# A change to a kernel

A Trainium2 kernel in raw Bass. Each change is traced through the code before it is run; then its result is given, and at the end why.

## The inputs

The reference program's inputs, by name, type and shape:

~~~text
x: float32 [4, 1024, 256]
cond_1024: float32 [4, 256]
ctx_1024: float32 [4, 64, 256]
L0_xcond_w_ada: float32 [256, 2304]
L0_xcond_b_ada: float32 [2304]
L0_xcond_w_qkv: float32 [256, 768]
L0_xcond_b_qkv: float32 [768]
L0_xcond_w_so: float32 [256, 256]
L0_xcond_b_so: float32 [256]
L0_xcond_w_q: float32 [256, 256]
L0_xcond_b_q: float32 [256]
L0_xcond_w_kv: float32 [256, 512]
L0_xcond_b_kv: float32 [512]
L0_xcond_w_co: float32 [256, 256]
L0_xcond_b_co: float32 [256]
L0_xcond_w_m1: float32 [256, 2048]
L0_xcond_b_m1: float32 [2048]
L0_xcond_w_m2: float32 [1024, 256]
L0_xcond_b_m2: float32 [256]
L1_xcond_Wq: float32 [256, 256]
L1_xcond_bq: float32 [256]
L1_xcond_Wkv: float32 [256, 512]
L1_xcond_bkv: float32 [512]
L1_xcond_Wp: float32 [256, 256]
L1_xcond_bp: float32 [256]
L1_xcond_Wss_q: float32 [256, 512]
L1_xcond_bss_q: float32 [512]
L1_xcond_Wss_kv: float32 [256, 512]
L1_xcond_bss_kv: float32 [512]
~~~

## The kernel

This version passes the check below. Parts that the changes do not touch are left out, as marked.

~~~python
from contextlib import ExitStack
import concourse.bass as bass
from concourse import mybir
F32 = mybir.dt.float32
F32R = mybir.dt.float32r
BF16 = mybir.dt.bfloat16
ALU = mybir.AluOpType
ACT = mybir.ActivationFunctionType
AX_X = mybir.AxisListType.X
P = 128
B, L, C = 4, 1024, 256
LC = 64
H, D = 16, 16
SHIFT = 64
HID = 1024
TOPK = 16
KC = C // P
HPC = P // D
PAIRS = H // 2
W = 4
BT = W * P
BLKS = L // BT
J = HID // P
# ... lines 24 to 26 left out
MSA, MCA, MLP, XQ, XKV = range(5)
NMOD = 5
CB = {}
_at = 0
for _name, _n in (("shift", NMOD * KC), ("scale", NMOD * KC), ("qk", 2 * KC), ("q2", KC), ("k0", KC),
                  ("m1", 2 * J), ("q3", KC), ("k1", KC)):
    CB[_name] = _at
    _at += _n
# ... lines 35 to 45 stand in the diff
            yield ("kT", a, c)
        for u in range(B // 2):
            yield ("vc", a, u)
def in_loop():
    def transposed(n, b):
        for c in range(KC):
            yield ("T", n, b, c)
    def qk_in(b):
# ... lines 54 to 143 left out
NB = 8
# ... lines 145 to 147 left out
PRE = list(before_loop())
# ... lines 149 to 152 left out
PLACE = {key: (n % NB, n // NB) for n, key in enumerate(PRE)}
# ... lines 154 to 157 left out
class Chain:
    def __init__(self, eng, sem):
        self.eng, self.sem, self.n = eng, sem, 0
    def step(self, instruction):
        self.n += 1
        instruction.then_inc(self.sem, 1)
    def wait(self):
        self.eng.wait_ge(self.sem, self.n)
# ... lines 166 to 169 left out
def build(nc, t_in, out):
    ctx = ExitStack()
    with ctx:
        def sb(name, shape, dt=F32):
            return ctx.enter_context(nc.sbuf_tensor(name, shape, dt))
        def sem(name):
            return ctx.enter_context(nc.semaphore(name))
        gate_d = nc.dram_tensor("gate_rows", [B, 3 * C], F32, kind="Internal").ap()
        kbd_d = nc.dram_tensor("keys_by_head", [2, B, P, KC * HPC * LC], F32, kind="Internal").ap()
        vbd_d = nc.dram_tensor("values_by_pair", [2, B, P, C], F32, kind="Internal").ap()
# ... lines 180 to 186 left out
        w_m2 = sb("w_m2", [P, J, C])
        chan = sb("chan", [P, NCB])
        rows = sb("rows", [P, 5, C])
        gate = sb("gate", [P, 3, C])
        gated_bias = sb("gated_bias", [P, 3, C])
        mod = sb("mod", [P, 2, NMOD, KC, B])
        cur = sb("cur", [P, 2, NMOD, KC])
        cur_msa = sb("cur_msa", [P, 2, KC])
# ... lines 195 to 200 stand in the diff
        minus_half = sb("minus_half", [P, W])
        xin = sb("xin", [P, W, C])
        x = sb("x", [P, BLKS, W, C])
        xh = sb("xh", [P, W, C])
        hT = sb("hT", [P, KC, BT])
        qk = sb("qk", [P, 2 * KC, BT])
        qr = sb("qr", [P, KC, BT], F32R)
        q_by_head = sb("q_by_head", [P, 2, HPC, KC, P])
# ... lines 209 to 211 left out
        oT = sb("oT", [P, KC, BT])
        stats = sb("stats", [P, W, 6])
        mv = sb("mv", [P, W, 2])
        veps = sb("veps", [P, W])
        rstd = sb("rstd", [P, W])
        negm = sb("negm", [P, W, H])
        mst = sb("mst", [P, W, P], BF16)
        mTs = sb("mTs", [P, BT], BF16)
        rden = sb("rden", [P, 2, BT])
# ... lines 221 to 224 left out
        kbd1r = sb("kbd1r", [P, KC, HPC * LC], F32R)
# ... lines 226 to 228 left out
        pT_self = pT.rearrange("p (n h q) -> p n h q", n=2, h=H)
        pT_cross = pT.rearrange("p (h q) -> p h q", h=PAIRS)
        S = arena[:, 4096:8192].rearrange("p (t n) -> p t n", t=W)
        hid = arena[:, 8192:12288].rearrange("p (j n) -> p j n", j=J)
        kT = hid[:, 0:KC, :]
        sa = rden
        q2T = hT
        def input_of(n, b):
            return qk[:, KC:, :] if (n, b) == (1, 1) else hT
        at = [0]
        def early(n):
            at[0] += n
            return arena[:, at[0] - n:at[0]]
# ... lines 242 to 265 stand in the diff
        s_silu_c = sem("condition_silu_done")
        s_mod = sem("modulations_done")
        s_gate = sem("gate_rows_done")
        s_src2 = sem("context_doubled")
        s_keys = sem("early_keys_done")
        s_keys_stored = sem("early_keys_stored")
        s_vals = sem("early_values_done")
        s_gate_stored = sem("gate_rows_stored")
        s_zero = sem("head_blocks_zeroed")
        s_const_ready = sem("constants_rounded")
        s_half = sem("exponent_set")
        s_xin = sem("x_loaded")
# ... lines 278 to 284 left out
        s_rstd = sem("rstd_done")
# ... lines 286 to 298 left out
        s_store = [sem("stored0"), sem("stored1")]
        s_held = {nc.vector: sem("vector_held"), nc.gpsimd: sem("gpsimd_held")}
        s_dve, s_act, s_pool = sem("vector_step"), sem("scalar_step"), sem("gpsimd_step")
        def hold(eng):
            eng.sem_inc(s_held[eng], 1)
        def ps(key):
            return bank[PLACE[key][0]][:]
        def fill_wait(pe, key, it):
            b, n = PLACE[key]
            if n:
                pe.wait_ge(drained[b], it * ROUNDS[b] + n)
        def filled_wait(eng, key, it, ago=0):
            b, n = PLACE[key]
            eng.wait_ge(filled[b], it * ROUNDS[b] + (n + 1 - ago * ROUNDS[b]))
        def drained_wait(eng, key, it, ago=0):
            b, n = PLACE[key]
            eng.wait_ge(drained[b], it * ROUNDS[b] + (n + 1 - ago * ROUNDS[b]))
        def fill(ins, key):
            ins.then_inc(filled[PLACE[key][0]], 1)
        def drain(ins, key):
            ins.then_inc(drained[PLACE[key][0]], 1)
# ... lines 320 to 324 left out
            return it * NLN + (LN[n, b] + 3)
        def tiles_no(n, b, it, t, ago=0):
            return it * (NLN * W) + ((LN[n, b] - ago * NLN) * W + B // 2 + W + t + 1)
        MOD_OF = {1: MSA, 2: MCA, 3: MLP, 4: XQ}
        TILES = BLKS * W
        block = ctx.enter_context(nc.Block())
        @block.sync
        def _(sp):
# ... lines 333 to 349 stand in the diff
            sp.wait_ge(s_gate, 2)
            sp.dma_start(gate_d, gate_out).then_inc(s_gate_stored, 16)
            for a in range(2):
                for b in range(B):
                    sp.wait_ge(s_keys, a * B + b + 1)
                    sp.dma_start(kbd_d[a, b].rearrange("p (c n) -> p c n", c=KC), keys_out[b]).then_inc(s_keys_stored, 16)
            sp.wait_ge(s_gate_stored, 16)
            sp.wait_ge(s_keys_stored, 2 * B * 16)
# ... lines 358 to 366 stand in the diff
                        filled_wait(sp, ("B", b, w - 2, 3), it)
                    elif w == 0:
                        drained_wait(sp, ("qk", b, KC - 1), it, 0 if b else 1)
                    for h in range(HPC):
                        r = slice(h * D, (h + 1) * D)
                        sp.dma_start(q_by_head[r, w % 2, h, :, :], qk[r, 0:KC, w * P:(w + 1) * P]).then_inc(s_qbh[w % 2], 16)
                def load(dst, src, done):
                    sp.dma_start(dst, src).then_inc(done, 16)
                def of_batch(a):
                    return a[bass.ds(it, 1)].rearrange("a p n -> (a p) n")
                load_q(0, 0)
                load_q(0, 1)
                filled_wait(sp, ("y", 4, 1, 1), it, 1)
                load(gate[:].rearrange("p g n -> p (g n)"), gate_d[bass.ds(it, 1), :].to_broadcast([P, 3 * C]), s_g)
                load(w_so[:], wv("w_so"), s_wso)
                load(kbd[:].rearrange("p c n -> p (c n)"), of_batch(kbd_d[0]), s_kv0)
                load(vbd0[:].rearrange("p c n -> p (c n)"), of_batch(vbd_d[0]), s_kv0)
                load_q(0, 2)
                sp.wait_ge(s_xb, it * NLN + BIAS[1, 0] + 2)
                load(xin[:, 0:W - 1, :], x_d[bass.ds(it * L + BT + SHIFT, BT - P), :].rearrange("(t p) n -> p t n", p=P), s_xin)
                load(xin[0:P - SHIFT, W - 1, :], x_d[bass.ds(it * L + L - P + SHIFT, P - SHIFT), :], s_xin)
                load(xin[P - SHIFT:P, W - 1, :], x_d[bass.ds(it * L, SHIFT), :], s_xin)
                load_q(0, 3)
                load(w_co[:], wv("w_co"), s_wco)
                load_q(1, 0)
                load_q(1, 1)
                load(w_m2[:], wv("w_m2"), s_wm2)
                load_q(1, 2)
                load_q(1, 3)
                if more:
                    sp.wait_ge(s_xb, it * NLN + BIAS[1, 1] + 2)
                    load_x_first(it * L + L)
# ... lines 399 to 405 stand in the diff
            sp.wait_ge(s_store[0], (B + 1) * 16)
            sp.wait_ge(s_store[1], (3 * B + 1) * 16)
        @block.gpsimd
        def _(pool):
            own = Chain(pool, s_pool)
            def rstd_of(n, eps):
                hold(pool)
                own.step(nc.gpsimd.tensor_scalar(veps[:, 0:n], mv[:, 0:n, 1], eps, 0.0, ALU.add, ALU.add))
                own.wait()
                nc.gpsimd.tensor_tensor(rstd[:, 0:n], veps[:, 0:n], minus_half[:, 0:n], ALU.pow).then_inc(s_rstd, 1)
            own.step(nc.gpsimd.memset(minus_half[:], -0.5))
            own.wait()
            nc.gpsimd.memset(q_by_head[:, 0], 0.0).then_inc(s_zero, 1)
# ... lines 419 to 427 stand in the diff
            def keys_by_head(b, w, it, ago=0):
                if w >= 2:
                    filled_wait(pool, ("A", b, w - 2, 3), it)
                else:
                    drained_wait(pool, ("qk", b, 2 * KC - 1), it, ago)
                for c in range(KC):
                    i = nc.gpsimd.tensor_tensor(k_by_head[:, w % 2, c], kT[:, c, w * P:(w + 1) * P].unsqueeze(1).to_broadcast([P, HPC, P]),
                                                head_mask[:].unsqueeze(2).to_broadcast([P, HPC, P]), ALU.mult)
                i.then_inc(s_kbh, 1)
            def one_pass(it, more):
                def add_bias(n, b):
                    pool.wait_ge(s_xh, tiles_no(n, b, it, W - 1, 1 if (n, b) == (1, 0) else 0))
                    src = x[:, b]
                    if n == 1:
                        src = xin[:]
                        pool.wait_ge(s_store[b], it * (48 if b else 16) + 16)
                    row = rows[:, 1, :] if n == 4 else gated_bias[:, n - 1, :]
                    nc.gpsimd.tensor_tensor(x[:, b], src, row.unsqueeze(1).to_broadcast([P, W, C]), ALU.add).then_inc(s_xb, 1)
# ... lines 446 to 451 left out
                def subtract_max(b, t):
# ... lines 453 to 455 left out
                    nc.gpsimd.tensor_tensor(eS[:], S[:, t, :].rearrange("p (h n) -> p h n", h=H),
                                            top[:, :, 0:1].to_broadcast([P, H, LC]), ALU.subtract).then_inc(s_dif, 1)
                keys_by_head(0, 2, it)
                pool.wait_ge(s_g, it * 16 + 16)
                nc.gpsimd.tensor_tensor(gated_bias[:], gate[:], rows[:, 2:5, :], ALU.mult).then_inc(s_gated, 1)
# ... lines 461 to 481 left out
                for t in range(W):
                    subtract_max(1, t)
                    if t == 0:
                        pool.wait_ge(s_kv1, it * 32 + 32)
                        hold(pool)
                        nc.gpsimd.tensor_scalar(kbd1r[:], kbd[:], 1.0, 0.0, ALU.mult, ALU.add).then_inc(s_kr, 1)
# ... lines 488 to 495 left out
                drained_wait(pool, ("y", 4, 0, 1), it)
                pool.dma_start(out[bass.ds(it * L + SHIFT, BT), :].rearrange("(t p) n -> p t n", p=P), x[:, 0]).then_inc(s_store[0], 16)
                if more:
                    keys_by_head(0, 1, it)
                drained_wait(pool, ("y", 4, 1, 1), it)
                pool.dma_start(out[bass.ds(it * L + BT + SHIFT, BT - P), :].rearrange("(t p) n -> p t n", p=P),
                               x[:, 1, 0:W - 1, :]).then_inc(s_store[1], 16)
                pool.dma_start(out[bass.ds(it * L + L - P + SHIFT, P - SHIFT), :], x[0:P - SHIFT, 1, W - 1, :]).then_inc(s_store[1], 16)
# ... lines 504 to 509 stand in the diff
                one_pass(it, True)
            one_pass(B - 1, False)
# ... lines 512 to 518 stand in the diff
                    act.wait_ge(s_mod, 2)
                    for c in range(KC):
                        filled_wait(act, ("Tc", c), 0)
                        for b in range(B):
                            r = slice(b * LC, (b + 1) * LC)
                            i = nc.scalar.activation(modT[:, c, r], ps(("Tc", c))[:, r], ACT.Identity,
                                                     bias=mod[:, 0, XKV, c, b:b + 1], scale=mod[:, 1, XKV, c, b:b + 1])
                        drain(i, ("Tc", c))
                    act.wait_ge(s_keys, B)
                for c in range(KC):
                    filled_wait(act, ("kT", a, c), 0)
                    n = CB["k0" if a == 0 else "k1"] + c
                    drain(nc.scalar.activation(keysT[:, c, :], ps(("kT", a, c))[:, 0:B * LC], ACT.Identity,
                                               bias=chan[:, n:n + 1]), ("kT", a, c))
            nc.scalar.preload_act_table_set("natural_log_exp_and_others")
            def modulated(n, b, it):
                table = cur_msa if n == 1 else cur[:, :, MOD_OF[n]]
                for c in range(KC):
                    filled_wait(act, ("T", n, b, c), it)
                    drain(nc.scalar.activation(input_of(n, b)[:, c, :], ps(("T", n, b, c)), ACT.Identity,
                                               bias=table[:, 0, c:c + 1], scale=table[:, 1, c:c + 1]), ("T", n, b, c))
            def biased(dst, key, n, it):
                filled_wait(act, key, it)
                drain(nc.scalar.activation(dst, ps(key), ACT.Identity, bias=chan[:, n:n + 1]), key)
            def both(dst, rounded, key, n, it):
                filled_wait(act, key, it)
                nc.scalar.activation(rounded, ps(key), ACT.Identity, bias=chan[:, n:n + 1])
                drain(nc.scalar.activation(dst, ps(key), ACT.Identity, bias=chan[:, n:n + 1]), key)
# ... lines 547 to 555 left out
            def one_pass(it, more):
                def project_q2(b):
                    filled_wait(act, ("q2", b, KC - 1), it)
                    for c in range(KC):
                        biased(q2T[:, c, :], ("q2", b, c), CB["q2"] + c, it)
                def self_denominator(b, w):
                    filled_wait(act, ("PV", b, w), it)
                    if w >= 2:
                        drained_wait(act, ("PV", b, w - 2), it)
                    r = rden[:, w % 2, 0:KC * P]
                    own.step(nc.scalar.activation(r, ps(("PV", b, w))[:, KC * P:], ACT.Ln))
                    own.wait()
                    nc.scalar.activation(r, r, ACT.Exp, scale=-1.0).then_inc(s_rd1, 1)
                def window(b, w):
                    key = ("mT", b, w)
                    filled_wait(act, key, it)
                    drain(nc.scalar.activation(mTs[:, w * P:(w + 1) * P], ps(key)[:, 0:P // 2].bitcast(BF16), ACT.Copy), key)
                    for g in range(4):
                        key = ("B", b, w, g)
                        filled_wait(act, key, it)
# ... lines 576 to 582 left out
                def take_scores(b):
                    for t in range(W):
                        for c in range(KC):
                            key = ("S", b, t, c)
                            filled_wait(act, key, it)
                            drain(nc.scalar.activation(S[:, t, c * BT:(c + 1) * BT], ps(key), ACT.Copy), key)
                def take_probs(b, tiles):
                    for t in tiles:
                        for c in range(KC):
                            key = ("TP", b, t, c)
                            filled_wait(act, key, it)
                            drain(nc.scalar.activation(pT_cross[:, 4 * c:4 * c + 4, t * P:(t + 1) * P],
                                                       ps(key).rearrange("p (h q) -> p h q", h=4), ACT.Copy), key)
                def cross_denominator(n, b):
                    for c in range(KC):
                        key = ("D", n, b, c)
                        filled_wait(act, key, it)
                        drain(nc.scalar.activation(rden[:, c, :], ps(key), ACT.Ln), key)
                        drained_wait(act, key, it)
                        nc.scalar.activation(rden[:, c, :], rden[:, c, :], ACT.Exp, scale=-1.0).then_inc(s_rd, 1)
                def silu(b, j):
                    if j >= 2:
                        drained_wait(act, ("ub", b, j - 2), it)
                    key = ("ua", b, j)
                    filled_wait(act, key, it)
                    drain(nc.scalar.activation(sa[:, j % 2, :], ps(key), ACT.Silu, bias=chan[:, CB["m1"] + j:CB["m1"] + j + 1]), key)
# ... lines 609 to 612 left out
                def last_scores(b):
                    key = ("mT3", b)
                    filled_wait(act, key, it)
                    drain(nc.scalar.activation(mTs[:], ps(key)[:, 0:BT // 2].bitcast(BF16), ACT.Copy), key)
                    for p in range(PAIRS):
                        key = ("B3", b, p)
                        filled_wait(act, key, it)
# ... lines 620 to 657 left out
                modulated(3, 1, it)
                for j in range(J):
                    silu(1, j)
                nc.scalar.preload_act_table_set("natural_log_exp_and_others")
                cross_denominator(4, 0)
                last_in(1)
                if more:
                    next_first(it)
# ... lines 666 to 671 stand in the diff
            one_pass(B - 1, False)
        @block.vector
        def _(dve):
            own = Chain(dve, s_dve)
            def moments_of(src, tiles):
                for t in tiles:
                    i = nc.vector.bn_stats(stats[:, t, :], src[:, t, :])
                own.step(i)
            def moments_done(n):
                own.wait()
                for t in range(n):
                    i = nc.vector.bn_aggr(mv[:, t, :], stats[:, t, :])
                i.then_inc(s_mv, 1)
# ... lines 685 to 733 stand in the diff
                for b in range(B):
                    for c in range(KC):
                        i = nc.vector.tensor_tensor(
                            keys_out[b][:, c, :].rearrange("p (h n) -> p h n", h=HPC),
# ... lines 738 to 743 stand in the diff
                    v = v_out[:, a, 2 * u:2 * u + 2, :]
                    drain(nc.vector.tensor_tensor(v, ps(key).rearrange("p (b n) -> p b n", b=2),
                                                  vrow[a].unsqueeze(1).to_broadcast([P, 2, C]), ALU.add), key)
                    drained_wait(dve, key, 0)
# ... lines 748 to 754 stand in the diff
                    key = ("y", n, b, u)
                    filled_wait(dve, key, it)
                    v = x[:, b, 2 * u:2 * u + 2, :]
                    drain(nc.vector.tensor_tensor(v, ps(key).rearrange("p (t n) -> p t n", t=2), v, ALU.add), key)
                    if after:
                        drained_wait(dve, key, it)
                        after(u)
            def layer_norm(n, b, it):
                if n == 1:
                    src = xin[:]
                    dve.wait_ge(s_xin, it * 64 + 64 + (0 if b else 16))
                    moments(src, W)
                else:
                    src = x[:, b]
                    residual(n - 1, b, it, lambda u: moments_of(src, range(2 * u, 2 * u + 2)))
                    moments_done(W)
                normalise_for(n, b, it)
            def normalise_for(n, b, it):
                src = xin[:] if n == 1 else x[:, b]
# ... lines 774 to 780 stand in the diff
                    filled_wait(dve, key, it)
                    for i in range(2):
                        dst = vpad[:, 2 * u + i].rearrange("p h (s n) -> p h s n", n=D)[:, :, 0:4:3, :]
                        ins = nc.vector.tensor_tensor(
                            dst, ps(key)[:, i * C:(i + 1) * C].rearrange("p (h s n) -> p h s n", s=2, n=D),
                            rows[:, 0, :].rearrange("p (h s n) -> p h s n", s=2, n=D), ALU.add)
                    drain(ins, key)
            def first_keys_by_head(b, it):
                for c in range(KC):
                    drained_wait(dve, ("qk", b, KC + c), it)
                    i = nc.vector.tensor_tensor(k_by_head[:, 0, c], kT[:, c, 0:P].unsqueeze(1).to_broadcast([P, HPC, P]),
                                                head_mask[:].unsqueeze(2).to_broadcast([P, HPC, P]), ALU.mult)
                i.then_inc(s_kbh0, 1)
            def msa_modulations(batch):
                nc.vector.tensor_copy(cur_msa[:].unsqueeze(3), mod[:, :, MSA, :, bass.ds(batch, 1)]).then_inc(s_cur_msa, 1)
            def one_pass(it, more):
                def split_max(slot, done):
                    own.step(nc.vector.tensor_copy(mst[:, slot, 0:H], negm[:, slot]))
                    own.wait()
                    nc.vector.tensor_tensor(mst[:, slot, H:2 * H], negm[:, slot], mst[:, slot, 0:H], ALU.subtract).then_inc(done, 1)
                def window_max(b, w):
                    for g in range(4):
                        key = ("A", b, w, g)
                        filled_wait(dve, key, it)
                        drain(nc.vector.tensor_reduce(negm[:, w, 4 * g:4 * g + 4], ps(key).rearrange("p (h n) -> p h n", h=4),
                                                      AX_X, ALU.max, negate=True), key)
                    drained_wait(dve, ("A", b, w, 3), it)
# ... lines 808 to 813 left out
                def cross_divide(n, b):
                    for c in range(KC):
                        key = ("O", n, b, c)
                        filled_wait(dve, key, it)
                        dve.wait_ge(s_rd, (it * 4 + {(2, 0): 0, (2, 1): 1, (4, 0): 2, (4, 1): 3}[n, b]) * KC + c + 1)
                        drain(nc.vector.tensor_tensor(oT[:, c, :], ps(key), rden[:, c, :], ALU.mult), key)
                def topk_step(b, t, s):
                    Sh = S[:, t, :].rearrange("p (h n) -> p h n", h=H)
                    if s == 0:
                        drained_wait(dve, ("S", b, t, KC - 1), it)
                    elif s == 1:
                        dve.wait_ge(s_top8, it * TILES + b * W + t + 1)
                    if s:
                        own.wait()
# ... lines 828 to 832 left out
                    for h in range(H):
                        eight = top[:, h, 0:8] if s < 2 else top[:, h, 8:16]
                        src = Sh[:, h, :] if s < 2 else left[:, h, :]
# ... lines 836 to 843 left out
                def gated_linear(b, j):
                    drained_wait(dve, ("ua", b, j), it)
                    key = ("ub", b, j)
                    filled_wait(dve, key, it)
                    n = CB["m1"] + J + j
                    drain(nc.vector.scalar_tensor_tensor(hid[:, j, :], ps(key), chan[:, n:n + 1], sa[:, j % 2, :],
                                                         ALU.add, ALU.mult), key)
                def last_max(b):
                    for t in range(W):
                        for c in range(KC):
                            key = ("A3", b, t, c)
                            filled_wait(dve, key, it)
                            drain(nc.vector.tensor_reduce(negm[:, t, HPC * c:HPC * (c + 1)], ps(key).rearrange("p (h n) -> p h n", h=HPC),
                                                          AX_X, ALU.max, negate=True), key)
                        drained_wait(dve, ("A3", b, t, KC - 1), it)
                        split_max(t, s_mst3)
                nc.vector.tensor_copy(cur[:].rearrange("p s m c -> p (s m c)").unsqueeze(2),
                                      mod[:].rearrange("p s m c b -> p (s m c) b")[:, :, bass.ds(it, 1)]).then_inc(s_cur, 1)
# ... lines 862 to 911 left out
                layer_norm(4, 1, it)
                cross_divide(4, 0)
                if more:
                    msa_modulations(it + 1)
                    layer_norm(1, 0, it)
                residual(4, 0, it)
                last_max(1)
                if more:
                    first_keys_by_head(0, it)
                cross_divide(4, 1)
                if more:
# ... lines 923 to 930 stand in the diff
            with dve.Fori(0, B - 1) as it:
                one_pass(it, True)
            one_pass(B - 1, False)
        @block.tensor
        def _(pe):
            def mm(dst, lhsT, rhs, start, stop):
                return nc.tensor.matmul(dst, lhsT, rhs, start=start, stop=stop)
            def layer_inputs(n, b, outputs, it):
                for first in range(0, len(outputs), 2):
                    for k in range(KC):
                        if first == 0:
                            drained_wait(pe, ("T", n, b, k), it)
                        for key, w, at in outputs[first:first + 2]:
                            if k == 0:
                                fill_wait(pe, key, it)
                            i = mm(ps(key), w[:, k, at:at + P], input_of(n, b)[:, k, :], k == 0, k == KC - 1)
                            if k == KC - 1:
                                fill(i, key)
            def channels(key, dst, weights, rhs, it):
                fill_wait(pe, key, it)
# ... lines 951 to 984 stand in the diff
                src = (srcT, modT)[a]
                for c in range(KC):
                    key = ("kT", a, c)
                    fill(channels(key, ps(key)[:, 0:B * LC], lambda k: w_kv[a][:, k, c * P:(c + 1) * P],
                                  lambda k: src[:, k, :], 0), key)
                pe.wait_ge(s_src2, a + 1)
                for u in range(B // 2):
                    key = ("vc", a, u)
                    for i_ in range(2):
                        i = channels(key, ps(key)[:, i_ * C:(i_ + 1) * C],
                                     lambda k: src2[:, k, 2 * u + i_].rearrange("p d n -> p (d n)"),
                                     lambda k: w_kv[a][:, k, C:2 * C], 0)
                    fill(i, key)
            pe.wait_ge(s_weights, 5 * 16)
            def transposed(n, b, it):
                for c in range(KC):
                    key = ("T", n, b, c)
                    fill_wait(pe, key, it)
# ... lines 1003 to 1018 left out
            def one_pass(it, more):
                def scores_for_max(b, w):
# ... lines 1021 to 1024 left out
                    for g in range(4):
                        key = ("A", b, w, g)
                        fill_wait(pe, key, it)
                        c, h = g // 2, (g % 2) * 4
                        fill(mm(ps(key), qr[:, c, w * P:(w + 1) * P], k_by_head[:, w % 2, c, h:h + 4, :], True, True), key)
                def scores_minus_max(b, w):
                    key = ("mT", b, w)
                    fill_wait(pe, key, it)
# ... lines 1033 to 1035 left out
                    for g in range(4):
                        key = ("B", b, w, g)
                        fill_wait(pe, key, it)
                        c, h = g // 2, (g % 2) * 4
                        mm(ps(key), kT[:, c, w * P:(w + 1) * P], q_by_head[:, w % 2, h:h + 4, c, :], True, False)
                        if g == 0:
                            drained_wait(pe, ("mT", b, w), it)
# ... lines 1043 to 1046 left out
                def window_values(b, w):
                    key = ("PV", b, w)
                    fill_wait(pe, key, it)
                    drained_wait(pe, ("B", b, w, 3), it)
# ... lines 1051 to 1060 left out
                def project(n, b):
                    w, src, chunks = {1: (w_so, oT, KC), 2: (w_co, oT, KC), 3: (w_m2, hid, J), 4: (w_p, oT, KC)}[n]
                    if n <= 3:
                        pe.wait_ge(s_gated, it * 4 + n + 1)
                    if n == 1:
                        drained_wait(pe, ("PV", b, W - 1), it)
                    elif n == 3:
                        drained_wait(pe, ("ub", b, J - 1), it)
                    else:
                        drained_wait(pe, ("O", n, b, KC - 1), it)
                    for u in range(2):
                        key = ("y", n, b, u)
                        fill_wait(pe, key, it)
# ... lines 1074 to 1079 left out
                def windows(b):
                    drained_wait(pe, ("v", b, 1), it, 0 if b else 1)
# ... lines 1082 to 1093 left out
                def scores(b, tiles):
                    if b == 0:
                        pe.wait_ge(s_kv0, it * 32 + 32)
                    drained_wait(pe, ("q2", b, KC - 1), it)
                    for t in tiles:
                        for c in range(KC):
                            key = ("S", b, t, c)
                            fill_wait(pe, key, it)
                            fill(mm(ps(key), q2T[:, c, t * P:(t + 1) * P], kbd[:, c, :], True, True), key)
                def values(n, b):
                    vals = vbd0 if n == 2 else vbd1
                    drained_wait(pe, ("TP", b, W - 1, KC - 1) if n == 2 else ("B3", b, PAIRS - 1), it)
                    for c in range(KC):
                        key = ("D", n, b, c)
                        fill_wait(pe, key, it)
# ... lines 1109 to 1112 left out
                        fill_wait(pe, key, it)
# ... lines 1114 to 1116 left out
                def probs(b, tiles):
                    for t in tiles:
                        pe.wait_ge(s_prob, it * TILES + b * W + t + 2)
                        for c in range(KC):
                            key = ("TP", b, t, c)
                            fill_wait(pe, key, it)
                            for p in range(4):
                                at = (4 * c + p) * P
# ... lines 1125 to 1133 left out
                def last_for_max(b):
                    pe.wait_ge(s_kr, it + 1)
                    drained_wait(pe, ("q3", b, KC - 1), it)
                    for t in range(W):
                        for c in range(KC):
                            key = ("A3", b, t, c)
                            fill_wait(pe, key, it)
                            fill(mm(ps(key), qr[:, c, t * P:(t + 1) * P], kbd1r[:, c, :], True, True), key)
                def last_scores(b):
                    def pair_rows(p):
                        at = 2 * p * P + P - LC
                        return head_rows[:].rearrange("p h n -> p (h n)")[:, at:at + 2 * LC]
                    def products(p):
                        key = ("B3", b, p)
                        fill_wait(pe, key, it)
# ... lines 1149 to 1155 left out
                    fill_wait(pe, key, it)
# ... lines 1157 to 1160 left out
                    drained_wait(pe, key, it)
# ... lines 1162 to 1206 left out
            def pass_over(key, it):
                fill_wait(pe, key, it)
                pe.sem_inc(filled[PLACE[key][0]], 1)
                pe.sem_inc(drained[PLACE[key][0]], 1)
# ... lines 1211 to 1222 left out
def kernel(**inputs):
    import numpy as np
    import concourse.bacc as bacc
    from concourse.bass_utils import run_bass_kernel_spmd
    def arr(name):
        return np.ascontiguousarray(inputs[name])
    def cols(v):
        return v.reshape(-1, P).T
    a, b = "L0_xcond_", "L1_xcond_"
    ada = arr(a + "b_ada").reshape(3, 3, C)
    ssq, sskv = arr(b + "bss_q").reshape(2, C), arr(b + "bss_kv").reshape(2, C)
    bqkv, bkv, bkv1 = arr(a + "b_qkv"), arr(a + "b_kv"), arr(b + "bkv")
    chan = np.concatenate([
        cols(np.concatenate([ada[0, 0], ada[1, 0], ada[2, 0], ssq[1], sskv[1]])),
        cols(np.concatenate([ada[0, 1], ada[1, 1], ada[2, 1], ssq[0], sskv[0]])),
        cols(bqkv[:2 * C]), cols(arr(a + "b_q")), cols(bkv[:C]), cols(arr(a + "b_m1")), cols(arr(b + "bq")), cols(bkv1[:C])], axis=1)
    rows = np.concatenate([bqkv[2 * C:], arr(b + "bp"), arr(a + "b_so"), arr(a + "b_co"), arr(a + "b_m2"), bkv[C:], bkv1[C:]])[None, :]
# ... lines 1240 to 1247 stand in the diff
        "ctxT": ctx.T.reshape(KC, P, B * LC).transpose(1, 0, 2),
# ... lines 1249 to 1255 stand in the diff
    }
    for n in ("w_ada", "w_qkv", "w_so", "w_q", "w_kv", "w_co", "w_m1", "w_m2"):
        arrays[n] = arr(a + n)
    for n in ("Wq", "Wkv", "Wp", "Wss_q", "Wss_kv"):
        arrays[n] = arr(b + n)
    arrays = {"in_" + k: np.ascontiguousarray(v) for k, v in arrays.items()}
    nc = bacc.Bacc("TRN2", target_bir_lowering=False, num_devices=1)
    t_in = {k[3:]: nc.dram_tensor(k, v.shape, mybir.dt.from_np(v.dtype), kind="ExternalInput").ap() for k, v in arrays.items()}
    out = nc.dram_tensor("out", [B * L, C], F32, kind="ExternalOutput").ap()
    build(nc, t_in, out)
    res = run_bass_kernel_spmd(nc, [arrays], core_ids=[0])
    return res.results[0]["out"].reshape(B, L, C)
~~~

## The check

Each version is built for the chip and then run in the instruction-level simulator with its race detector on. The run must end, and the outputs must be finite and agree with the reference within bounds. A version can fail by a data race, a semaphore race, a deadlock, NaN or inf, wrong values, a read of memory that it has not written, or a refusal by the build. The simulator fills memory that was never written with NaN and refuses most reads of bytes that still belong to an earlier tile. The race detector takes semaphore waits and drains, with what follows from them, as order. Queue order serves between TensorE's matmuls and transposes, except in the row-tile case below; on another engine it does not order a compute instruction's write after an earlier compute instruction's read, whatever the distance. It also counts as data races, when nothing orders them, two engines on one PSUM bank and 32-partition quadrant, reads included; two matmuls from different row tiles of one tiling mode into one bank and quadrant; and two Pool instructions in which different Q7 cores both read or both write the same 16 partitions, the cores being counted from each operand's start partition. A wait on an engine's compute instruction covers its earlier compute instructions. Most reads of SBUF or PSUM bytes last written under another tensor's name are refused, padding included.

## Change 1, to the kernel above

~~~diff
--- before.py
+++ after.py
@@ -35,11 +35,11 @@
 NCB = _at
 ROWS = ("v_self", "p", "so", "co", "m2", "v0", "v1")
 def before_loop():
-    yield ("mod",)
-    for i in range(2):
-        yield ("gate", i)
     for a in range(2):
         if a == 1:
+            yield ("mod",)
+            for i in range(2):
+                yield ("gate", i)
             for c in range(KC):
                 yield ("Tc", c)
         for c in range(KC):
@@ -195,6 +195,7 @@
         ident = sb("ident", [P, P])
         identb = sb("identb", [P, P], BF16)
         head_rows = sb("head_rows", [P, H, P], BF16)
+        head_select = sb("head_select", [P, H])
         head_mask = sb("head_mask", [P, HPC])
         pair_mask = sb("pair_mask", [P, 2 * D])
         ones_half = sb("ones_half", [P, 2, 2 * D])
@@ -242,24 +243,25 @@
         w_ada = early(KC * 9 * C).rearrange("p (k n) -> p k n", k=KC)
         w_ss = [early(KC * 2 * C).rearrange("p (k n) -> p k n", k=KC) for _ in range(2)]
         w_kv = [early(KC * 2 * C).rearrange("p (k n) -> p k n", k=KC) for _ in range(2)]
+        src2 = early(KC * B * 2 * LC).rearrange("p (k b d n) -> p k b d n", k=KC, b=B, d=2)
         v_out = early(2 * B * C).rearrange("p (a b n) -> p a b n", a=2, b=B)
-        src2 = early(KC * B * 2 * LC).rearrange("p (k b d n) -> p k b d n", k=KC, b=B, d=2)
         keysT = early(KC * B * LC).rearrange("p (k n) -> p k n", k=KC)
-        srcT = hT[:, 0, :].rearrange("p (k n) -> p k n", k=KC)
-        modT = hT[:, 1, :].rearrange("p (k n) -> p k n", k=KC)
+        x1 = x[:, 1].rearrange("p t n -> p (t n)").rearrange("p (a k n) -> p a k n", a=2, k=KC)
+        srcT = x1[:, 0]
+        modT = x1[:, 1]
         x_keys = x[:, 0].rearrange("p t n -> p (t n)").rearrange("p (c n) -> p c n", c=KC)
         keys_out = [kbd[:], x_keys, left[:].rearrange("p (c h) n -> p c (h n)", c=KC),
                     eS[:].rearrange("p (c h) n -> p c (h n)", c=KC)]
-        ctx_rows = xin[:, 0:2, :]
+        ctx_rows = rden[:, 1, :].rearrange("p (t n) -> p t n", t=B // 2)
         condT = rden[:, 0, 0:KC * B].rearrange("p (k b) -> p k b", k=KC)
         scondT = rden[:, 0, 16:16 + KC * B].rearrange("p (k b) -> p k b", k=KC)
         gate_in = oT[0:B, :, :].rearrange("p k n -> p (k n)")[:, 0:3 * C]
         gate_out = qk[0:B, 0:2, :].rearrange("p k n -> p (k n)")[:, 0:3 * C]
         vrow = [qk[:, KC, 0:C], qk[:, KC, C:2 * C]]
-        head_rows_f = x[:].rearrange("p b t n -> p (b t n)")
         bank = [ctx.enter_context(nc.psum_tensor(f"bank{i}", [P, BT], F32)) for i in range(NB)]
         filled = [sem(f"filled{i}") for i in range(NB)]
         drained = [sem(f"drained{i}") for i in range(NB)]
+        s_context = sem("context_and_weights_loaded")
         s_early = sem("early_inputs_loaded")
         s_consts = sem("constants_loaded")
         s_weights = sem("weights_loaded")
@@ -333,17 +335,21 @@
             def wv(name):
                 return t_in[name].rearrange("(k p) n -> p k n", p=P)
             for dst, src in ((condT, t_in["condT"]), (srcT, t_in["ctxT"]), (ctx_rows, t_in["ctx_rows"]),
-                             (chan[:], t_in["chan"]), (gate_in, t_in["gate_bias"].to_broadcast([B, 3 * C])),
-                             (rows[:].rearrange("p r n -> p (r n)"), t_in["rows"][:, 0:5 * C].to_broadcast([P, 5 * C])),
-                             (vrow[0], t_in["rows"][:, 5 * C:6 * C].to_broadcast([P, C])),
-                             (vrow[1], t_in["rows"][:, 6 * C:7 * C].to_broadcast([P, C])),
-                             (w_ada, wv("w_ada")), (w_ss[0], wv("Wss_q")), (w_ss[1], wv("Wss_kv")),
-                             (w_kv[0], wv("w_kv")), (w_kv[1], wv("Wkv"))):
+                             (chan[:], t_in["chan"]), (w_kv[0], wv("w_kv")),
+                             (head_mask[:], t_in["head_mask"]), (pair_mask[:], t_in["pair_mask"]),
+                             (vrow[0], t_in["rows"][:, 5 * C:6 * C].to_broadcast([P, C]))):
+                sp.dma_start(dst, src).then_inc(s_context, 16)
+            x_d = t_in["x"]
+            def load_x_first(token):
+                sp.dma_start(xin[:], x_d[bass.ds(token + SHIFT, BT), :].rearrange("(t p) n -> p t n", p=P)).then_inc(s_xin, 16)
+            load_x_first(0)
+            for dst, src in ((w_ada, wv("w_ada")), (w_ss[0], wv("Wss_q")), (w_ss[1], wv("Wss_kv")),
+                             (gate_in, t_in["gate_bias"].to_broadcast([B, 3 * C])), (ident[:], t_in["ident"]),
+                             (w_kv[1], wv("Wkv")), (vrow[1], t_in["rows"][:, 6 * C:7 * C].to_broadcast([P, C]))):
                 sp.dma_start(dst, src).then_inc(s_early, 16)
-            for dst, src in ((ident[:], t_in["ident"]), (head_rows_f, t_in["head_rows"]),
-                             (head_mask[:], t_in["head_mask"]),
-                             (pair_mask[:], t_in["pair_mask"]),
-                             (ones_half[:].rearrange("p s n -> p (s n)"), t_in["ones_half"])):
+            for dst, src in ((head_select[:], t_in["head_select"]),
+                             (ones_half[:].rearrange("p s n -> p (s n)"), t_in["ones_half"]),
+                             (rows[:].rearrange("p r n -> p (r n)"), t_in["rows"][:, 0:5 * C].to_broadcast([P, 5 * C]))):
                 sp.dma_start(dst, src).then_inc(s_consts, 16)
             for dst, name in ((w_qkv, "w_qkv"), (w_q2, "w_q"), (w_m1, "w_m1"), (w_q3, "Wq"), (w_p, "Wp")):
                 sp.dma_start(dst[:], wv(name)).then_inc(s_weights, 16)
@@ -358,9 +364,6 @@
             sp.wait_ge(s_store[0], 16)
             sp.wait_ge(s_store[1], 16)
             sp.wait_ge(s_zero, 2)
-            x_d = t_in["x"]
-            def load_x_first(token):
-                sp.dma_start(xin[:], x_d[bass.ds(token + SHIFT, BT), :].rearrange("(t p) n -> p t n", p=P)).then_inc(s_xin, 16)
             def one_pass(it, more):
                 def load_q(b, w):
                     if w >= 2:
@@ -399,7 +402,6 @@
                 filled_wait(sp, ("S", 1, W - 1, KC - 1), it)
                 load(kbd[:].rearrange("p c n -> p (c n)"), of_batch(kbd_d[1]), s_kv1)
                 load(vbd1[:].rearrange("p c n -> p (c n)"), of_batch(vbd_d[1]), s_kv1)
-            load_x_first(0)
             with sp.Fori(0, B - 1) as it:
                 one_pass(it, True)
             one_pass(B - 1, False)
@@ -419,9 +421,6 @@
             pool.sem_inc(s_xb, 1)
             pool.wait_ge(s_mv, 1)
             rstd_of(B // 2, EPS1)
-            for a in range(2):
-                pool.wait_ge(s_vals, 2 * (a + 1))
-                pool.dma_start(vbd_d[a].rearrange("b p n -> p b n"), v_out[:, a]).then_inc(s_store[a], 16)
             def rstd_step(n, b, it):
                 pool.wait_ge(s_mv, moments_no(n, b, it))
                 rstd_of(W, EPS1 if n == 4 else EPS0)
@@ -504,6 +503,9 @@
                 pool.dma_start(out[bass.ds(it * L, SHIFT), :], x[P - SHIFT:P, 1, W - 1, :]).then_inc(s_store[1], 16)
                 own.restart()
             rstd_step(1, 0, -1)
+            for a in range(2):
+                pool.wait_ge(s_vals, 2 * (a + 1))
+                pool.dma_start(vbd_d[a].rearrange("b p n -> p b n"), v_out[:, a]).then_inc(s_store[a], 16)
             keys_by_head(0, 1, -1)
             own.restart()
             with pool.Fori(0, B - 1) as it:
@@ -512,7 +514,7 @@
         @block.scalar
         def _(act):
             own = Chain(act, s_act)
-            act.wait_ge(s_early, 13 * 16)
+            act.wait_ge(s_context, 8 * 16)
             nc.scalar.activation(scondT, condT, ACT.Silu).then_inc(s_silu_c, 1)
             for a in range(2):
                 if a == 1:
@@ -666,6 +668,7 @@
                 last_scores(1)
                 cross_denominator(4, 1)
                 own.restart()
+            act.wait_ge(s_gate_stored, 16)
             next_first(-1)
             with act.Fori(0, B - 1) as it:
                 one_pass(it, True)
@@ -685,49 +688,23 @@
             def moments(src, n):
                 moments_of(src, range(n))
                 moments_done(n)
-            def normalise(src, n):
+            def normalise(dst, src, n):
                 for t in range(n):
-                    nc.vector.tensor_scalar(xh[:, t, :], src[:, t, :], mv[:, t, 0:1], rstd[:, t:t + 1],
+                    nc.vector.tensor_scalar(dst[:, t, :], src[:, t, :], mv[:, t, 0:1], rstd[:, t:t + 1],
                                             ALU.subtract, ALU.mult).then_inc(s_xh, 1)
             dve.sem_inc(s_prob, 1)
             nc.vector.memset(vpad[:], 0.0)
             nc.vector.memset(mst[:], 0.0)
-            dve.wait_ge(s_early, 13 * 16)
+            nc.vector.memset(q_by_head[:, 1], 0.0).then_inc(s_zero, 1)
+            dve.wait_ge(s_context, 8 * 16)
             moments(ctx_rows, B // 2)
             def double_context(src):
                 for k in range(KC):
                     i = nc.vector.tensor_copy(src2[:, k], src[:, k, :].rearrange("p (b n) -> p b n", b=B)
                                               .unsqueeze(2).to_broadcast([P, B, 2, LC]))
                 i.then_inc(s_src2, 1)
-            double_context(srcT)
-            dve.wait_ge(s_rstd, 1)
-            normalise(ctx_rows, B // 2)
-            dve.wait_ge(s_consts, 5 * 16)
-            nc.vector.tensor_copy(identb[:], ident[:])
-            nc.vector.tensor_copy(head_rows[:].rearrange("p h n -> p (h n)"), head_rows_f).then_inc(s_const_ready, 1)
-            filled_wait(dve, ("mod",), 0)
-            half = NMOD * KC
-            for s in range(2):
-                bias = chan[:, s * half:(s + 1) * half].unsqueeze(2).to_broadcast([P, half, B])
-                i = nc.vector.scalar_tensor_tensor(
-                    mod[:, s].rearrange("p m c b -> p (m c) b"),
-                    ps(("mod",))[:, s * half * B:(s + 1) * half * B].rearrange("p (m b) -> p m b", b=B),
-                    float(s), bias, ALU.add, ALU.add)
-                i.then_inc(s_mod, 1)
-            dve.wait_ge(s_mod, 2)
-            dve.sem_inc(drained[PLACE[("mod",)][0]], 1)
-            for i in range(2):
-                filled_wait(dve, ("gate", i), 0)
-                n = (2 - i) * C
-                own.step(nc.vector.tensor_tensor(gate_out[:, i * 2 * C:i * 2 * C + n], ps(("gate", i))[0:B, 0:n],
-                                                 gate_in[:, i * 2 * C:i * 2 * C + n], ALU.add))
-                own.wait()
-                dve.sem_inc(drained[PLACE[("gate", i)][0]], 1)
-                dve.sem_inc(s_gate, 1)
-            for a in range(2):
-                if a == 1:
-                    drained_wait(dve, ("Tc", 1), 0)
-                    double_context(modT)
+            def early_keys(a):
+                if a:
                     dve.wait_ge(s_keys_stored, B * 16)
                 for c in range(KC):
                     drained_wait(dve, ("kT", a, c), 0)
@@ -738,6 +715,7 @@
                             keysT[:, c, b * LC:(b + 1) * LC].unsqueeze(1).to_broadcast([P, HPC, LC]),
                             head_mask[:].unsqueeze(2).to_broadcast([P, HPC, LC]), ALU.mult)
                     i.then_inc(s_keys, 1)
+            def early_values(a):
                 for u in range(B // 2):
                     key = ("vc", a, u)
                     filled_wait(dve, key, 0)
@@ -748,7 +726,26 @@
                     v = v.rearrange("p b (h n) -> p (b h) n", n=2 * D)
                     nc.vector.tensor_tensor(v, v, pair_mask[:].unsqueeze(1).to_broadcast([P, 2 * PAIRS, 2 * D]),
                                             ALU.mult).then_inc(s_vals, 1)
-            nc.vector.memset(q_by_head[:, 1], 0.0).then_inc(s_zero, 1)
+            def modulations_and_gates():
+                filled_wait(dve, ("mod",), 0)
+                half = NMOD * KC
+                for s in range(2):
+                    bias = chan[:, s * half:(s + 1) * half].unsqueeze(2).to_broadcast([P, half, B])
+                    i = nc.vector.scalar_tensor_tensor(
+                        mod[:, s].rearrange("p m c b -> p (m c) b"),
+                        ps(("mod",))[:, s * half * B:(s + 1) * half * B].rearrange("p (m b) -> p m b", b=B),
+                        float(s), bias, ALU.add, ALU.add)
+                    i.then_inc(s_mod, 1)
+                dve.wait_ge(s_mod, 2)
+                dve.sem_inc(drained[PLACE[("mod",)][0]], 1)
+                for i in range(2):
+                    filled_wait(dve, ("gate", i), 0)
+                    n = (2 - i) * C
+                    own.step(nc.vector.tensor_tensor(gate_out[:, i * 2 * C:i * 2 * C + n], ps(("gate", i))[0:B, 0:n],
+                                                     gate_in[:, i * 2 * C:i * 2 * C + n], ALU.add))
+                    own.wait()
+                    dve.sem_inc(drained[PLACE[("gate", i)][0]], 1)
+                    dve.sem_inc(s_gate, 1)
             def residual(n, b, it, after=None):
                 dve.wait_ge(s_xb, it * NLN + BIAS[n, b] + 2)
                 for u in range(2):
@@ -774,7 +771,7 @@
                 dve.wait_ge(s_rstd, moments_no(n, b, it))
                 if LN[n, b]:
                     filled_wait(dve, ("T", *ORDER[LN[n, b] - 1], 1), it)
-                normalise(src, W)
+                normalise(xh, src, W)
             def take_values(b, it):
                 for u in range(2):
                     key = ("v", b, u)
@@ -923,8 +920,22 @@
                     take_values(0, it)
                 residual(4, 1, it)
                 own.restart()
+            double_context(srcT)
+            dve.wait_ge(s_rstd, 1)
+            normalise(ctx_rows, ctx_rows, B // 2)
+            layer_norm(1, 0, -1)
+            early_values(0)
+            early_keys(0)
+            dve.wait_ge(s_early, 7 * 16)
+            nc.vector.tensor_copy(identb[:], ident[:])
+            dve.wait_ge(s_consts, 3 * 16)
+            nc.vector.tensor_copy(head_rows[:], head_select[:].unsqueeze(2).to_broadcast([P, H, P])).then_inc(s_const_ready, 1)
+            modulations_and_gates()
             msa_modulations(0)
-            layer_norm(1, 0, -1)
+            drained_wait(dve, ("Tc", 1), 0)
+            double_context(modT)
+            early_values(1)
+            early_keys(1)
             first_keys_by_head(0, -1)
             take_values(0, -1)
             own.restart()
@@ -951,34 +962,37 @@
                 for k in range(KC):
                     i = mm(dst, weights(k), rhs(k), k == 0, k == KC - 1)
                 return i
-            pe.wait_ge(s_early, 13 * 16)
-            pe.wait_ge(s_silu_c, 1)
-            for s in range(2):
-                for m in range(NMOD):
-                    for c in range(KC):
-                        if m <= MLP:
-                            w, col = w_ada, (3 * m + s) * C + c * P
-                        else:
-                            w, col = w_ss[m - XQ], (1 - s) * C + c * P
-                        at = ((s * NMOD + m) * KC + c) * B
-                        for k in range(KC):
-                            i = mm(ps(("mod",))[:, at:at + B], w[:, k, col:col + P], scondT[:, k, :], k == 0, k == KC - 1)
-            fill(i, ("mod",))
-            for i_ in range(2):
-                for m in ((MSA, MCA), (MLP,))[i_]:
-                    at = (m - 2 * i_) * C
-                    for k in range(KC):
-                        i = mm(ps(("gate", i_))[0:B, at:at + C], scondT[:, k, :], w_ada[:, k, (3 * m + 2) * C:(3 * m + 3) * C],
-                               k == 0, k == KC - 1)
-                fill(i, ("gate", i_))
+            pe.wait_ge(s_context, 8 * 16)
             for a in range(2):
                 if a == 1:
+                    pe.wait_ge(s_early, 7 * 16)
+                    pe.wait_ge(s_silu_c, 1)
+                    fill_wait(pe, ("mod",), 0)
+                    for s in range(2):
+                        for m in range(NMOD):
+                            for c in range(KC):
+                                if m <= MLP:
+                                    w, col = w_ada, (3 * m + s) * C + c * P
+                                else:
+                                    w, col = w_ss[m - XQ], (1 - s) * C + c * P
+                                at = ((s * NMOD + m) * KC + c) * B
+                                for k in range(KC):
+                                    i = mm(ps(("mod",))[:, at:at + B], w[:, k, col:col + P], scondT[:, k, :], k == 0, k == KC - 1)
+                    fill(i, ("mod",))
+                    for i_ in range(2):
+                        fill_wait(pe, ("gate", i_), 0)
+                        for m in ((MSA, MCA), (MLP,))[i_]:
+                            at = (m - 2 * i_) * C
+                            for k in range(KC):
+                                i = mm(ps(("gate", i_))[0:B, at:at + C], scondT[:, k, :], w_ada[:, k, (3 * m + 2) * C:(3 * m + 3) * C],
+                                       k == 0, k == KC - 1)
+                        fill(i, ("gate", i_))
                     pe.wait_ge(s_xh, B // 2)
                     pe.wait_ge(s_const_ready, 1)
                     for c in range(KC):
                         fill_wait(pe, ("Tc", c), 0)
                         for t in range(B // 2):
-                            i = nc.tensor.transpose(ps(("Tc", c))[:, t * P:(t + 1) * P], xh[:, t, c * P:(c + 1) * P], ident[:])
+                            i = nc.tensor.transpose(ps(("Tc", c))[:, t * P:(t + 1) * P], ctx_rows[:, t, c * P:(c + 1) * P], ident[:])
                         fill(i, ("Tc", c))
                     for c in range(KC):
                         drained_wait(pe, ("Tc", c), 0)
@@ -1240,8 +1254,8 @@
     ctx = arr("ctx_1024").reshape(B * LC, C)
     r, one = np.arange(P), np.float32(1)
     head = np.arange(H)
-    head_rows = np.zeros((P, H, P), np.float32)
-    head_rows[:2 * H] = ((r[:2 * H] % H)[:, None] == head[None, :])[:, :, None]
+    head_select = np.zeros((P, H), np.float32)
+    head_select[:2 * H] = (r[:2 * H] % H)[:, None] == head[None, :]
     arrays = {
         "x": arr("x").reshape(B * L, C),
         "condT": arr("cond_1024").T.reshape(KC, P, B).transpose(1, 0, 2),
@@ -1249,7 +1263,7 @@
         "ctx_rows": ctx.reshape(B // 2, P, C).transpose(1, 0, 2),
         "chan": chan, "gate_bias": ada[:, 2].reshape(1, 3 * C), "rows": rows,
         "ident": np.eye(P, dtype=np.float32),
-        "head_rows": head_rows.reshape(P, H * P),
+        "head_select": head_select,
         "head_mask": (r[:, None] // D == np.arange(HPC)[None, :]).astype(np.float32),
         "pair_mask": (r[:, None] // LC == np.arange(2 * D)[None, :] // D).astype(np.float32),
         "ones_half": np.repeat(np.eye(2, dtype=np.float32), D, axis=1).reshape(1, 4 * D).repeat(P, axis=0),
~~~

### Trace

1. Hunks in order.
- `before_loop`: `mod` and two `gate` keys move behind a=0's keys. This touches the PSUM bank of the first seven pre-loop keys.
- `head_select` [P, H] is added and `head_rows_f` dropped.
- Arena: `src2` and `v_out` swap. `srcT` and `modT` move to `x[:, 1]`, `ctx_rows` to `rden[:, 1]`.
- New semaphore `s_context`.
- SP: loads are split 8/7/3 over `s_context`, `s_early`, `s_consts`. The first `xin` load moves ahead.
- Pool: the `vbd_d` stores move behind `rstd_step(1, 0, -1)`.
- Scalar: waits on `s_context`, and a new wait on `s_gate_stored` before `next_first(-1)`.
- Vector: `normalise` takes `dst`. Early work is reordered, with `layer_norm(1, 0, -1)` now before `early_values(0)`.
- PE: `mod` and `gate` products move into a=1. Transposes read `ctx_rows`.
- Host: `head_select` array.

2. Load counts. `s_context`: condT, srcT, ctx_rows, chan, w_kv[0], head_mask, pair_mask, vrow[0] = 8, waits 128. `s_early`: w_ada, two w_ss, gate_in, ident, w_kv[1], vrow[1] = 7, waits 112. `s_consts`: head_select, ones_half, rows = 3, waits 48. All agree, and each wait asks for the full total, which is what the Trainium skill on DMA requires.

3. Arena in elements. w_ada 0:4608, w_ss to 6656, w_kv to 8704, src2 8704:9728, v_out 9728:11776, keysT 11776:12288. `kT` is 8192:9216, over w_kv[1] and src2. Does Scalar write `kT` while PE still reads them? The `qk` fills follow all a=1 products on PE, and matmuls complete in program order, so the filled wait covers those reads. `v_out` no longer meets `kT`, so the later stores are harmless there.

4. `x[:, 0]` holds `x_keys`, and `xin` no longer waits for the key stores. Can Pool's `add_bias(1, 0)` overwrite keys being stored? It needs `gated_bias`, behind `pool.wait_ge(s_g, it * 16 + 16)`. SP issues that gate load only after `sp.wait_ge(s_keys_stored, 2 * B * 16)`. Closed.

5. Scalar writes q into `qk[:, 0:KC]`, where `gate_out` sits. SP stores `gate_out` and `act.wait_ge(s_gate_stored, 16)` precedes `next_first(-1)`. `vrow` lies in chunk KC, and q does not touch it.

6. Statistics. `moments(ctx_rows, 2)` raises `s_mv` to 1, Pool raises `s_rstd`, and Vector waits for 1 before normalising in place. The next `bn_stats` follow that wait, so the old `stats` reads are finished. The new `bn_aggr` writes to `mv` follow `own.wait()`, which covers the earlier normalise reads of `mv`. Pool rewrites `rstd` only after the next `s_mv`. `s_xh` becomes 2 for the context and 6 after `xh`, and PE's wait for 2 names the context tiles. No race here.

7. `src2` reuse. `double_context(modT)` follows `drained_wait(dve, ("Tc", 1), 0)`. That drain follows PE's Tc fill, itself behind the a=0 `vc` reads. Closed. `early_keys(1)` waits for 64 on `s_keys_stored`. Only four stores can have been issued then, since the fifth needs `s_keys` 5.

8. Bank rounds of the new PRE, n % 8: 0 kT00, 1 kT01, 2 vc00, 3 vc01, 4 mod, 5 gate0, 6 gate1, 7 Tc0, then second round 0 Tc1, 1 kT10, 2 kT11, 3 vc10, 4 vc11. `fill_wait` for Tc1 needs kT00 drained, and for vc11 needs mod drained. Both drains come from work ahead of them, so the order itself has no cycle.

9. The moved `layer_norm(1, 0, -1)`. Its `s_xin` wait is -64 + 64 + 16 - 16 by the code's `(0 if b else 16)`: -64 + 64 + 16 = 16, met by the early load. `normalise_for` then has `if LN[n, b]: filled_wait(dve, ("T", *ORDER[LN[n, b] - 1], 1), it)`. Is it skipped at it = -1? `tiles_no(1, 0, -1, 0)` must be 3 after two context tiles: -4·NLN + 4·LN + 7 = 3, so LN[1, 0] = NLN - 1, which is not zero. The wait is issued, and the norm before it in `one_pass` is (4, 1).

10. What value does it ask? filled[b] >= n + 1 - ROUNDS[b] for key T(4,1,1). `fill_wait` for T(1,0) at it = -1 must continue where PRE ended, so T(4,1,1) stands for a slot among PRE's last fills, less the keys between. The placement of loop keys is left out. Scalar drains D(4,0) first, then T(4,1), two `q3`, then T(1,0). PE's `project(4, 0)` may add two `y` keys. With consecutive banks, and T(1,0) right behind the 13 keys, two keys between give slot 10, which is kT11. Four then give slot 8, which is Tc1.

11. Can those fills come while Vector stands in that wait? PE reaches Tc only past `pe.wait_ge(s_const_ready, 1)`. Its only increment is Vector's `head_rows` copy, now after `layer_norm(1, 0, -1)`. PE can fill the first four keys, mod, gate0 and gate1, and then stops. So banks 5 and 6 at 1 are reachable, but bank 7 at 1 or banks 0 to 4 at 2 are not. Previously this norm followed all a=1 work, so any such count was already met. A wait for kT11 or Tc1 closes a cycle: Vector waits for PE, and PE waits for Vector's constants.

12. Remaining operands. The `head_select` broadcast copy into BF16 is an SBUF-to-SBUF Vector operation of 0 and 1 values, exact. Both `s_zero` increments still occur. In-place normalising on Vector uses equal input and output elements.

13. Weighing: data and counts close wherever visible. The one place left open is the norm's filled wait at it = -1, moved ahead of the increment that releases PE. The exact slot rests on omitted placement, and with T(1,0) right behind the 13 keys only about six or more intervening keys would make it harmless. The visible engine orders suggest fewer. The forecast is a hang in the prologue. Should it pass, this wait is the riskiest access, satisfied by an early fill.

Verdict before the run: it deadlocks (chance of passing: 42 in 100).

### Result

The version passed the check.

## Why change 1 passed

A near version failed with a data race:

~~~text
RaceCondition: Single-core race (core 0)
WRITE(qk) without proper synchronization with prior op READ(qk) that updates gate_rows_stored to 16, but this WRITE only waited on gate_rows_stored >= 0. The prior op is SDMA packets on HWDGE queue of SP (qSPDynamicHW) engines 0,1,2,3 (#24 on engine 0).
Prior Instruction I-77 :  SP DMACopy wait:S[gate_rows_done]>=2 out=[dt.float32@gate_rows_set:[[768, 4], [1, 768]]] in=[dt.float32@qk_set:[[2048, 4], [1, 768]]] queue=qSPDynamicHW mode=Copy oob_is_err=True cce_op=AluOpType.bypass single_packet=False ant_dge_precooked=True  update:S[gate_rows_stored]+=16
[cut]
~~~

From that version to this one:

~~~diff
--- before.py
+++ after.py
@@ -244,6 +244,6 @@
         w_ss = [early(KC * 2 * C).rearrange("p (k n) -> p k n", k=KC) for _ in range(2)]
         w_kv = [early(KC * 2 * C).rearrange("p (k n) -> p k n", k=KC) for _ in range(2)]
+        src2 = early(KC * B * 2 * LC).rearrange("p (k b d n) -> p k b d n", k=KC, b=B, d=2)
         v_out = early(2 * B * C).rearrange("p (a b n) -> p a b n", a=2, b=B)
-        src2 = early(KC * B * 2 * LC).rearrange("p (k b d n) -> p k b d n", k=KC, b=B, d=2)
         keysT = early(KC * B * LC).rearrange("p (k n) -> p k n", k=KC)
         x1 = x[:, 1].rearrange("p t n -> p (t n)").rearrange("p (a k n) -> p a k n", a=2, k=KC)
@@ -669,4 +669,5 @@
                 cross_denominator(4, 1)
                 own.restart()
+            act.wait_ge(s_gate_stored, 16)
             next_first(-1)
             with act.Fori(0, B - 1) as it:
~~~

The weakest place is Scalar's first write into `qk`. `gate_out = qk[0:B, 0:2, :]...[:, 0:3 * C]` gives 4 partitions of 768 floats there, which SP stores to `gate_d`. In the old kernel SP reached `load_x_first(0)` only after `sp.wait_ge(s_gate_stored, 16)`. Everything derived from x, including the projections into `qk`, was therefore behind that store.

The change issues the x load before any of those waits, so the chain x, norm, transpose, projection no longer carries that order. `act.wait_ge(s_gate_stored, 16)` before `next_first(-1)` supplies it directly.

The near version lacks this line. Its message names the read of `qk_set:[[2048, 4], [1, 768]]` by I-77, which should raise `gate_rows_stored` to 16, against a WRITE(qk) that waited only for 0. The writer is cut; it is likely Scalar's q projection.

The other differing lines swap `src2` and `v_out`. In the near version `v_out` starts at 8704 and overlaps `kT` (8192:9216), while its stores had lost the same SP protection. Now `src2` lies there, read only by PE, and `v_out` starts at 9728. The printed part of the message does not show that second race, so it is inferred from the layout.

The rule comes from the message and agrees with the Trainium skill on DMA: of the counts on a DMA's own semaphore, only the full increment, 16 here, shows the transfer complete.

On a chip. No chip run of this version is shown, and a pass in the simulator leaves that open.

The trace in hindsight. Steps 10 and 13 led the forecast wrong. Step 9 derived rightly that `filled_wait(dve, ("T", *ORDER[LN[n, b] - 1], 1), it)` is issued, though its first sum for `s_xin`, with a trailing - 16, is a slip; the code gives -64 + 64 + 16 = 16, as it then says. Step 11 is right as a conditional: a wait for kT11 or Tc1 would close a cycle. But step 10 guessed the keys between T(4, 1, 1) and T(1, 0, 0) as two or four, and step 13 wrote that the printed orders "suggest fewer" than six. The placement of loop keys is left out, and nothing printed supports that. The printed Vector code has eight ("A3", 1, t, c) keys in the same stretch of the pass, whose place relative to the transposes is not printed. The pass shows that the wait was met.

Steps 3 and 5 did quote what keeps the version right: `v_out` off `kT`, and the new Scalar wait. Neither said which order had vanished, namely SP's waits on `s_gate_stored` and `s_store` ahead of the x load. Reading hunks 4 and 6 against the kept SP waits would have shown that, and that this is the main risk. The hang named as the fault is absent from the passing version.

To carry over. When a first load is moved ahead of waits on stores, list every buffer those stores read and check that each later writer on another engine still has a wait that leads back to the store, its own or through another engine's, or that the buffer no longer overlaps. A hang should not be forecast from a slot count whose placement is not printed.
